# A change to a kernel

A Trainium2 kernel in Tile for eight cores. Each change is traced through the code before it is run; then its result is given, and at the end why.

## The inputs

From the reference program:

~~~python
kernel_name = 'mk_xattn_ffn_d1_seqx_r4_ca4cc9'
~~~

The reference program's inputs, by name, type and shape, before any split over the cores:

~~~text
x: bfloat16 [2, 512, 256]
ctx_1024: bfloat16 [2, 1024, 256]
L0_xattn_W_Q: bfloat16 [256, 256]
L0_xattn_b_Q: bfloat16 [256]
L0_xattn_W_K: bfloat16 [256, 256]
L0_xattn_b_K: bfloat16 [256]
L0_xattn_W_V: bfloat16 [256, 256]
L0_xattn_b_V: bfloat16 [256]
L0_xattn_W_O: bfloat16 [256, 256]
L0_xattn_b_O: bfloat16 [256]
L0_ffn_router_w: bfloat16 [8, 256]
L0_ffn_router_bias: bfloat16 [8]
L0_ffn_sw1: bfloat16 [256, 512]
L0_ffn_sw3: bfloat16 [256, 512]
L0_ffn_sw2: bfloat16 [512, 256]
L0_ffn_ew1: bfloat16 [8, 256, 256]
L0_ffn_ew2: bfloat16 [8, 256, 256]
~~~

## The kernel

This version passes the check below.

~~~python
import numpy as np
from concourse import bass, mybir
from concourse.libnrt import PhysicalAddress, get_dma_mask_from_physical, logical_to_physical_core_id
BF = mybir.dt.bfloat16
FH = mybir.dt.float16
F32 = mybir.dt.float32
I32 = mybir.dt.int32
ACT = mybir.ActivationFunctionType
ALU = mybir.AluOpType
AX = mybir.AxisListType
ET = mybir.EngineType
P = 128
Q2 = P // 2
H = 16
DK = 16
DV = DK + 1
D = 256
FK = 2 * D
FV = 2 * H * DV
GROUPS = [list(range(8))]
BOUND_SQ = (4.0 * 60.0) ** 2
def input_shard_spec():
    return {
        "x": ("core_a", ("core_b", "hbm"), None),
        "ctx_1024": ("core_a", ("core_b", "hbm"), None),
    }
def arm_phys(arm, r):
    base = arm.logical - arm.logical % 8
    phys = logical_to_physical_core_id(base + r, arm.node_id_4)
    return PhysicalAddress.from_phys(phys, node_id=arm.node_id_4)
def kernel(tc, ins, outs):
    nc = tc.nc
    out = outs[0]
    x = ins["x"][0]
    ctx = ins["ctx_1024"][0]
    W = {k: ins["L0_xattn_W_" + k] for k in "QKVO"}
    bias = {k: ins["L0_xattn_b_" + k] for k in "QKVO"}
    rw, rb = ins["L0_ffn_router_w"], ins["L0_ffn_router_bias"]
    sw1, sw3, sw2 = ins["L0_ffn_sw1"], ins["L0_ffn_sw3"], ins["L0_ffn_sw2"]
    ew1, ew2 = ins["L0_ffn_ew1"], ins["L0_ffn_ew2"]
    with (
        tc.sbuf_pool(name="sb", bufs=1) as sb,
        tc.sbuf_pool(name="wk", bufs=2) as wk,
        tc.psum_pool(name="pss", bufs=2) as pss,
        tc.psum_pool(name="psw", bufs=3) as psw,
        tc.psum_pool(name="psa", bufs=1) as psa,
    ):
        gath = [sb.tile([P, 3, D], BF, name="gath0"), sb.tile([P, 4, D], BF, name="gath1")]
        final = sb.tile([P, D], BF, name="final")
        ko = sb.tile([P, FK], BF, name="ko")
        vo = sb.tile([P, FV], BF, name="vo")
        kp = sb.tile([P, 3, FK], BF, name="kp")
        vp = sb.tile([P, 3, FV], BF, name="vp")
        body(tc, nc, sb, wk, pss, psw, psa, gath, final, ko, vo, kp, vp, x, ctx, W, bias,
             rw, rb, sw1, sw3, sw2, ew1, ew2)
        nc.sync.dma_start(out[0, 0:P, :], final[:])
        nc.scalar.dma_start(out[0, P:4 * P, :].rearrange("(r p) d -> p r d", p=P), gath[0][:])
        nc.sync.dma_start(out[1].rearrange("(r p) d -> p r d", p=P), gath[1][:])
def body(tc, nc, sb, wk, pss, psw, psa, gath, final, ko, vo, kp, vp, x, ctx, W, bias,
         rw, rb, sw1, sw3, sw2, ew1, ew2):
    order = tc.manual_schedule(engines={ET.PE, ET.Activation, ET.DVE, ET.Pool})
    with order:
        x_sb = sb.tile([P, D], BF, name="x_sb")
        ctxn = sb.tile([P, 2, D], BF, name="ctxn")
        wn = {k: sb.tile([P, 2, D], BF, name="wn" + k) for k in "QKVO"}
        def wload(eng, k):
            eng.dma_start(wn[k][:], W[k].rearrange("(n p) d -> p n d", p=P))
        bq = sb.tile([P, 2], BF, name="bq")
        bk = sb.tile([P, 2], BF, name="bk")
        nc.sync.dma_start(x_sb[:], x[:, :])
        wload(nc.scalar, "Q")
        nc.sync.dma_start(ctxn[:], ctx.rearrange("(n p) d -> p n d", p=P))
        wload(nc.scalar, "K")
        with nc.allow_non_contiguous_dma(reason="small bias columns"):
            nc.sync.dma_start(bk[:], bias["K"].rearrange("(c p) -> p c", p=P))
            nc.sync.dma_start(bq[:], bias["Q"].rearrange("(c p) -> p c", p=P))
        wload(nc.sync, "V")
        nc.scalar.preload_act_table_set("natural_log_exp_and_others")
        scr = sb.tile([P, P], BF, name="scr")
        nc.vector.memset(scr[:], 0.0)
        eps = sb.tile([P, 1], F32, name="eps")
        nc.vector.memset(eps[:], 1e-5)
        ident = sb.tile([P, P], BF, name="ident")
        nc.gpsimd.memset(ident[:], 1.0)
        nc.gpsimd.affine_select(ident[:], ident[:], pattern=[[1, P]], compare_op=ALU.is_equal,
                                fill=0.0, base=0, channel_multiplier=-1)
        hm = sb.tile([P, 8], BF, name="hm")
        nc.gpsimd.memset(hm[:], 1.0)
        nc.gpsimd.affine_select(hm[:], hm[:], pattern=[[-DK, 8]], compare_op=ALU.is_ge,
                                fill=0.0, base=0, channel_multiplier=1)
        nc.gpsimd.affine_select(hm[:], hm[:], pattern=[[DK, 8]], compare_op=ALU.is_ge,
                                fill=0.0, base=DK - 1, channel_multiplier=-1)
        hmf = sb.tile([P, 8, P], BF, name="hmf")
        nc.vector.tensor_copy(hmf[:], hm[:].unsqueeze(2).to_broadcast([P, 8, P]))
        idh = sb.tile([P, P], FH, name="idh")
        nc.gpsimd.tensor_copy(idh[:], ident[:])
        kvo_v = vo[:].rearrange("p (k h d) -> p k h d", k=2, h=H)
        nc.gpsimd.memset(kvo_v[:, :, :, DK:DV], 1.0)
        kv_cc = tc.collective(replica_groups=GROUPS, shared_outs=[kp[:], vp[:]], sems=6)
        cc = kv_cc.__enter__()
        bo_b = sb.tile([P, D], BF, name="bo_b")
        bv_b = sb.tile([P, D], BF, name="bv_b")
        nc.gpsimd.dma_start(bv_b[:], bias["V"].rearrange("(o d) -> o d", o=1).to_broadcast([P, D]))
        nc.gpsimd.dma_start(bo_b[:], bias["O"].rearrange("(o d) -> o d", o=1).to_broadcast([P, D]))
        rwn = sb.tile([8, D], BF, name="rwn")
        nc.gpsimd.dma_start(rwn[:], rw[:, :])
        rb_b = sb.tile([P, 8], BF, name="rb_b")
        nc.gpsimd.dma_start(rb_b[:], rb.rearrange("(o d) -> o d", o=1).to_broadcast([P, 8]))
        sw1_sb = sb.tile([P, 2, 512], BF, name="sw1_sb")
        sw3_sb = sb.tile([P, 2, 512], BF, name="sw3_sb")
        sw2_sb = sb.tile([P, 4, D], BF, name="sw2_sb")
        ew1_sb = sb.tile([P, 8, 2, D], BF, name="ew1_sb")
        ew2_sb = sb.tile([P, 8, 2, D], BF, name="ew2_sb")
        wload(nc.sync, "O")
        nc.sync.dma_start(sw1_sb[:], sw1.rearrange("(k p) h -> p k h", p=P))
        nc.sync.dma_start(sw3_sb[:], sw3.rearrange("(k p) h -> p k h", p=P))
        def transposes(dst, src, idt):
            nc.tensor.transpose(dst, src, idt)
        def dummy(n):
            ps = pss.tile([P, 4, P], F32, name="ps_d", tag="s")
            for _ in range(n):
                nc.tensor.matmul(ps[:], lhsT=scr[:], rhs=scr[:].unsqueeze(1).to_broadcast([P, 4, P]),
                                 start=True, stop=True)
        wT = {k: sb.tile([P, 2, D], BF, name="wT" + k) for k in "QKV"}
        def wtrans(k):
            ps = pss.tile([P, 2, D], BF, name="ps_wv", tag="s") if k == "V" else psw.tile([P, 2, D], BF, name="ps_wt", tag="w")
            for oc in range(2):
                for ic in range(2):
                    nc.tensor.transpose(ps[:, ic, oc * P:(oc + 1) * P], wn[k][:, oc, ic * P:(ic + 1) * P], ident[:])
            return ps
        dummy(6)
        st = sb.tile([P, 6], F32, name="st")
        mv = sb.tile([P, 2], F32, name="mv")
        rs = sb.tile([P, 1], F32, name="rs")
        nc.vector.bn_stats(st[:], x_sb[:])
        nc.vector.bn_aggr(mv[:], st[:])
        nc.scalar.activation(rs[:], mv[:, 1:2], ACT.Ln, bias=eps[:], scale=1.0)
        nc.scalar.activation(rs[:], rs[:], ACT.Exp, bias=0.0, scale=-0.5)
        nc.scalar.copy(wT["Q"][:], wtrans("Q")[:])
        xn = sb.tile([P, D], FH, name="xn")
        nc.vector.tensor_scalar(xn[:], x_sb[:], mv[:, 0:1], rs[:], op0=ALU.subtract, op1=ALU.mult)
        psc = psw.tile([P, 2, D], BF, name="ps_ct", tag="w")
        for ic in range(2):
            for j in range(2):
                nc.tensor.transpose(psc[:, ic, j * P:(j + 1) * P], ctxn[:, j, ic * P:(ic + 1) * P], ident[:])
        ctxT = sb.tile([P, 2, D], BF, name="ctxT")
        nc.vector.tensor_copy(ctxT[:], psc[:])
        psx = psw.tile([P, 2, P], FH, name="ps_xt", tag="w")
        for ic in range(2):
            nc.tensor.transpose(psx[:, ic, :], xn[:, ic * P:(ic + 1) * P], idh[:])
        xnT = sb.tile([P, 2, P], FH, name="xnT")
        nc.scalar.copy(xnT[:], psx[:])
        nc.vector.tensor_copy(wT["K"][:], wtrans("K")[:])
        def kproj(oc, k0, k1):
            ps = psw.tile([P, k1 - k0], F32, name="ps_k", tag="w")
            for ic in range(2):
                nc.tensor.matmul(ps[:], lhsT=wT["K"][:, ic, oc * P:(oc + 1) * P],
                                 rhs=ctxT[:, ic, k0:k1], start=ic == 0, stop=ic == 1)
            if oc == 0:
                nc.scalar.activation(ko[:, k0:k1], ps[:], ACT.Identity, bias=bk[:, 0:1], scale=1.0)
            else:
                nc.vector.tensor_scalar(ko[:, D:2 * D], ps[:], bk[:, 1:2], None, op0=ALU.add)
        qT = sb.tile([P, 2, P], BF, name="qT")
        psq = psw.tile([P, 2, P], F32, name="ps_q", tag="w")
        for oc in range(2):
            for ic in range(2):
                nc.tensor.matmul(psq[:, oc, :], lhsT=wT["Q"][:, ic, oc * P:(oc + 1) * P],
                                 rhs=xnT[:, ic, :], start=ic == 0, stop=ic == 1)
            nc.scalar.activation(qT[:, oc, :], psq[:, oc, :], ACT.Identity, bias=bq[:, oc:oc + 1], scale=1.0)
            if oc == 0:
                kproj(0, 0, P)
        qbd = sb.tile([P, 2, 2, 8, Q2], BF, name="qbd")
        def qblock(oc, a):
            qs = slice(a * Q2, a * Q2 + Q2)
            nc.vector.tensor_tensor(qbd[:, oc, a], qT[:, oc:oc + 1, qs].to_broadcast([P, 8, Q2]),
                                    hmf[:, :, qs], op=ALU.mult)
        kproj(0, P, D)
        psv_t = wtrans("V")
        qblock(0, 0)
        qblock(0, 1)
        nc.vector.tensor_copy(wT["V"][:], psv_t[:])
        qblock(1, 0)
        qblock(1, 1)
        def kslot(s):
            return ko[:] if s == 0 else kp[:, s - 1, :]
        def vslot(s):
            return (vo[:] if s == 0 else vp[:, s - 1, :]).rearrange("p (k h d) -> p k h d", k=2, h=H)
        def tile_of(s, kb, c):
            return [(c, 0), (c, 1)] if s == 0 else [(0, c), (1, c)]
        def scores(s, kb, c, split=None):
            big = pss.tile([P, 2, 8, Q2], F32, name="ps_s", tag="s")
            units = tile_of(s, kb, c)
            def kt(oc, rows):
                return kslot(s)[rows, oc * D + kb * P:oc * D + (kb + 1) * P]
            if split:
                halves = [split[0].tile([P, 8, Q2], F32, name="ps_4", tag=split[1])[:], big[:, 1]]
                pts = []
                for (oc, a), half in zip(units, halves):
                    nc.tensor.matmul(half, lhsT=kt(oc, slice(0, P)), rhs=qbd[:, oc, a], start=True, stop=True)
                for half in halves:
                    pts.append(wk.tile([P, 8, Q2], BF, name="pt4", bufs=4)[:])
                    nc.scalar.activation(pts[-1], half, ACT.Exp, bias=0.0, scale=0.25)
                return [[pt[:, 2 * j:2 * j + 2, :] for j in range(4)] for pt in pts]
            big = big[:].rearrange("p r (u h) q -> p r u h q", u=2)
            for oc, a in units:
                for r in range(2):
                    rows, hs = slice(r * 64, r * 64 + 64), slice(r * 4, r * 4 + 4)
                    u = a if s == 0 else oc
                    nc.tensor.matmul(big[:, r, u], lhsT=kt(oc, rows), rhs=qbd[rows, oc, a, hs, :], start=True, stop=True)
            pt = wk.tile([P, 2, 2, 4, Q2], BF, name="pt8", bufs=4)
            nc.scalar.activation(pt[:], big, ACT.Exp, bias=0.0, scale=0.25)
            return [[pt[:, j // 2, u, 2 * (j % 2):2 * (j % 2) + 2, :] for j in range(4)] for u in range(2)]
        def pv(s, kb, c, pts):
            vv = vslot(s)
            for (oc, a), pt in zip(tile_of(s, kb, c), pts):
                for j in range(4):
                    h = oc * 8 + 2 * j
                    nc.tensor.matmul(av[a][:, h // 2, :, :], lhsT=pt[j], rhs=vv[:, kb, h:h + 2, :],
                                     start=s == 0 and kb == 0 and h == 0, stop=s == 3 and kb == 1, skip_group_check=True)
        pend = [(0, 0, 0, scores(0, 0, 0, (psa, "a")))]
        av = [psw.tile([P, 8, 2, DV], F32, name="av0", tag="w"), psa.tile([P, 8, 2, DV], F32, name="av1", tag="a")]
        kproj(1, 0, D)
        pend.append((0, 1, 0, scores(0, 1, 0)))
        psv = psw.tile([P, 2, D], F32, name="ps_v", tag="w")
        for j in range(2):
            for ic in range(2):
                nc.tensor.matmul(psv[:, j, :], lhsT=ctxT[:, ic, j * P:(j + 1) * P],
                                 rhs=wT["V"][:, ic, :], start=ic == 0, stop=ic == 1)
        nc.vector.tensor_tensor(kvo_v[:, :, :, 0:DK], psv[:].rearrange("p j (h d) -> p j h d", h=H),
                                bv_b[:].rearrange("p (o h d) -> p o h d", o=1, h=H).to_broadcast([P, 2, H, DK]), op=ALU.add)
        xb = sb.tile([P, D], F32, name="xb")
        xbc = sb.tile([P, D], F32, name="xbc")
        xh = sb.tile([P, D], BF, name="xh")
        xl = sb.tile([P, D], BF, name="xl")
        stb = sb.tile([P, 6], F32, name="stb")
        mvb = sb.tile([P, 2], F32, name="mvb")
        cmat = sb.tile([P, 2, D], BF, name="cmat")
        woc = sb.tile([P, 2, D], FH, name="woc")
        woT = sb.tile([P, 2, D], BF, name="woT")
        rwT = sb.tile([P, 2, 8], BF, name="rwT")
        rbt = sb.tile([P, 8], F32, name="rbt")
        iota8 = sb.tile([P, 8], F32, name="iota8")
        onesv = sb.tile([P, P], BF, name="onesv")
        ones1 = sb.tile([P, P], BF, name="ones1")
        def prep_pool():
            nc.gpsimd.memset(cmat[:], -1.0 / D)
            for c in range(2):
                nc.gpsimd.affine_select(cmat[:, c, :], cmat[:, c, :], pattern=[[1, D]], compare_op=ALU.not_equal,
                                        fill=1.0 - 1.0 / D, base=-c * P, channel_multiplier=-1)
            nc.gpsimd.memset(onesv[:], 1.0 / D)
            nc.gpsimd.memset(ones1[:], 1.0)
            nc.gpsimd.iota(iota8[:], pattern=[[1, 8]], base=0, channel_multiplier=0,
                           allow_small_or_imprecise_dtypes=True)
        prep_pool()
        for arm in tc.SwitchCoreId([ET.Pool], n=512):
            rank = arm.logical % 8
            grp = rank - rank % 4
            for i, (own, peer) in enumerate(((ko, kp), (vo, vp))):
                for d in range(1, 4):
                    dst = arm_phys(arm, grp + (rank + d) % 4)
                    mask = get_dma_mask_from_physical(arm.pa.phys, dst.phys)
                    cc.remote_dma(peer[:, d - 1, :], own[:], remote_sem=cc.sems[3 * i + d - 1],
                                  pid=dst.pnc, routing_id=dst.rid, dma_engine_mask=mask)
            for i, peer in enumerate((kp, vp)):
                for s in range(3):
                    src = arm_phys(arm, grp + (rank - s - 1) % 4)
                    m = get_dma_mask_from_physical(src.phys, arm.pa.phys)
                    cc.wait_inc(cc.sems[3 * i + s], bin(m).count("1"), acquire=[peer[:, s, :]])
        kv_cc.__exit__(None, None, None)
        for g in gath:
            nc.gpsimd.memset(g[:], 0.0)
        with tc.collective(replica_groups=GROUPS, shared_outs=[g[:] for g in gath], sems=2, stream="gather") as cc:
            nc.sync.dma_start(sw2_sb[:], sw2.rearrange("(k p) h -> p k h", p=P))
            nc.gpsimd.tensor_tensor(xb[:], x_sb[:], bo_b[:], op=ALU.add)
            for s in range(3):
                nc.gpsimd.tensor_copy(ew1_sb[0:1, 0, 0, s:s + 1], vp[0:1, s, 0:1])
            nc.gpsimd.tensor_copy(ew2_sb[0:1, 0, 0, 0:1], vp[0:1, 2, 0:1])
            for t, src in ((ew1_sb, ew1), (ew2_sb, ew2)):
                nc.sync.dma_start(t[:].rearrange("p e k h -> p (e k) h"), src.rearrange("e (k p) h -> p (e k) h", p=P))
            def prep_a():
                nc.vector.bn_stats(stb[:], xb[:])
                nc.vector.bn_aggr(mvb[:], stb[:])
                nc.gpsimd.tensor_scalar(xbc[:], xb[:], mvb[:, 0:1], None, op0=ALU.subtract)
                nc.gpsimd.tensor_copy(xh[:], xbc[:])
                nc.gpsimd.tensor_tensor(xl[:], xbc[:], xh[:], op=ALU.subtract)
            pieces = {}
            wo_p = sb.tile([P, 2, 2, P], BF, name="wo_p")
            def prep_w():
                for par in range(2):
                    nc.vector.tensor_copy(wo_p[:, :, par, :].rearrange("p o (j i) -> p o j i", i=DK),
                                          wn["O"][:].rearrange("p o (j a i) -> p o j a i", a=2, i=DK)[:, :, :, par, :])
            def prep_b(jc, oc):
                if oc == 0:
                    pieces["wo"] = psw.tile([P, D], F32, name="ps_wo", tag="w")
                ps = pieces["wo"]
                nc.tensor.matmul(ps[:], lhsT=wo_p[:, oc, jc, :], rhs=cmat[:, oc, :],
                                 start=oc == 0, stop=oc == 1)
                if oc == 1:
                    nc.vector.tensor_copy(woc[:, jc, :], ps[:])
            def prep_c():
                ps = psw.tile([P, 2, 8], BF, name="ps_rw", tag="w")
                for c in range(2):
                    nc.tensor.transpose(ps[:, c, :], rwn[:, c * P:(c + 1) * P], ident[0:8, 0:8])
                nc.vector.tensor_scalar(rwT[:], ps[:], -1.0, None, op0=ALU.mult)
                nc.vector.scalar_tensor_tensor(rbt[:], iota8[:], -(2.0 ** -22), rb_b[:], op0=ALU.mult, op1=ALU.add)
            def prep_d(oc):
                if oc == 0:
                    pieces["wt"] = psw.tile([P, 2, D], BF, name="ps_wt", tag="w")
                ps = pieces["wt"]
                for jc in range(2):
                    nc.tensor.transpose(ps[:, jc, oc * P:(oc + 1) * P], wo_p[:, oc, jc, :], ident[:])
                if oc == 1:
                    nc.vector.tensor_copy(woT[:], ps[:])
            blk = sb.tile([P, P], BF, name="blk")
            kmx = sb.tile([P, 2, 5], F32, name="kmx")
            sqs = {}
            def norm_sq(s):
                w = P if s == 4 else D
                sq = wk.tile([P, 2, D], BF, name="sqn", bufs=2)
                sh = wk.tile([P, 2, P], BF, name="sqh", bufs=2)
                sqs[s] = so = wk.tile([P, 2, P // 2], BF, name="sqo", bufs=5)
                if s == 4:
                    nc.vector.tensor_copy(blk[:].rearrange("p (h i) -> p h i", h=8), hmf[:, :, 0:DK])
                    kk = qT[:]
                else:
                    kk = kslot(s).rearrange("p (a b) -> p a b", a=2)
                nc.vector.tensor_tensor(sq[:, :, 0:w], kk, kk, op=ALU.mult)
                if s == 4:
                    nc.vector.tensor_tensor(so[:], sq[:, :, 0:w // 2], sq[:, :, w // 2:w], op=ALU.max)
                else:
                    nc.vector.tensor_tensor(sh[:], sq[:, :, 0:w // 2], sq[:, :, w // 2:w], op=ALU.max)
                    nc.vector.tensor_tensor(so[:], sh[:, :, 0:w // 4], sh[:, :, w // 4:w // 2], op=ALU.max)
            def norm_max(s):
                ps = psw.tile([P, 2, P // 2], F32, name="ps_n", tag="w")
                nc.tensor.matmul(ps[:], lhsT=blk[:], rhs=sqs[s][:], start=True, stop=True)
                nc.vector.reduce_max(kmx[:, :, s], ps[:], axis=AX.X)
            okc = sb.tile([P, 2], BF, name="okc")
            oki = sb.tile([P, 1], I32, name="oki")
            km = sb.tile([P, 2], F32, name="km")
            nok = [None]
            def flag_a():
                nc.vector.reduce_max(km[:], kmx[:, :, 0:4], axis=AX.X)
                nc.vector.tensor_tensor(km[:], km[:], kmx[:, :, 4], op=ALU.mult)
                nc.vector.tensor_scalar(okc[:], km[:], BOUND_SQ, None, op0=ALU.is_le)
            def flag_b():
                ps = psw.tile([P, 1], F32, name="ps_f", tag="w")
                for c in range(2):
                    nc.tensor.matmul(ps[:], lhsT=ones1[:], rhs=okc[:, c:c + 1], start=c == 0, stop=c == 1)
                nc.vector.tensor_copy(oki[:], ps[:])
            def flag_c():
                _, (v,) = nc.values_load_multi_w_load_instructions(
                    oki[0:1, 0:1], engines=[ET.PE, ET.Activation, ET.DVE, ET.Pool, ET.SP], min_val=0, max_val=2 * P)
                nok[0] = v
            rec = [sb.tile([P, 8], F32, name=f"rec{a}") for a in range(2)]
            attn = [sb.tile([P, 8, DK], FH, name=f"attn{a}") for a in range(2)]
            attnT = [sb.tile([P, 2, Q2], FH, name=f"attnT{a}") for a in range(2)]
            def norm_a(a):
                nc.vector.reciprocal(rec[a][:], av[a][:, :, 0, DK])
                for par in range(2):
                    r = slice(par * Q2, par * Q2 + Q2)
                    nc.vector.tensor_tensor(attn[a][r], av[a][r, :, par, 0:DK],
                                            rec[a][r].unsqueeze(2).to_broadcast([Q2, 8, DK]), op=ALU.mult)
            def norm_b(a):
                ps = psw.tile([P, 2, Q2], FH, name="ps_at", tag="w")
                nc.tensor.transpose(ps[:].rearrange("p a q -> p (a q)"), attn[a][:].rearrange("p j d -> p (j d)"), idh[:])
                nc.vector.tensor_copy(attnT[a][:], ps[:])
            xcT = [sb.tile([P, 2, Q2], FH, name=f"xcT{a}") for a in range(2)]
            sq2 = [sb.tile([P, 2, Q2], BF, name=f"sq2{a}") for a in range(2)]
            xfT = [sb.tile([P, 2, Q2], FH, name=f"xfT{a}") for a in range(2)]
            rstd0 = sb.tile([P, Q2], F32, name="rstd0")
            def resid(a, xc=None):
                if xc is None:
                    xc = psw.tile([P, 2, Q2], F32, name="ps_xc", tag="w")[:]
                for part in range(2):
                    for dc in range(2):
                        nc.tensor.matmul(xc[:, dc, :], lhsT=(xh, xl)[part][:, dc * P:(dc + 1) * P],
                                         rhs=ident[:, a * Q2:(a + 1) * Q2],
                                         start=part == 0 and dc == 0, stop=False, skip_group_check=True)
                return xc
            def oproj(a, xc):
                for par in range(2):
                    for dc in range(2):
                        nc.tensor.matmul(xc[:, dc, :], lhsT=woc[:, par, dc * P:(dc + 1) * P], rhs=attnT[a][:, par, :],
                                         start=False, stop=par == 1, skip_group_check=True)
            def var_row(a, var):
                for dc in range(2):
                    nc.tensor.matmul(var, lhsT=onesv[:], rhs=sq2[a][:, dc, :], start=dc == 0, stop=dc == 1)
            def first_a(xc=None):
                pieces["xc0"] = resid(0, xc)
            def first_b():
                oproj(0, pieces["xc0"])
                nc.vector.tensor_copy(xcT[0][:], pieces["xc0"])
                nc.vector.tensor_tensor(sq2[0][:], xcT[0][:], xcT[0][:], op=ALU.mult)
            def first_c(var=None):
                if var is None:
                    var = psw.tile([P, Q2], F32, name="ps_var0", tag="w")[:]
                pieces["var0"] = var
                var_row(0, var)
            def first_d():
                nc.scalar.activation(rstd0[:], pieces["var0"], ACT.Ln, bias=eps[:], scale=1.0)
                nc.scalar.activation(rstd0[:], rstd0[:], ACT.Exp, bias=0.0, scale=-0.5)
            def first_e():
                nc.vector.tensor_tensor(xfT[0][:], xcT[0][:], rstd0[:].unsqueeze(1).to_broadcast([P, 2, Q2]), op=ALU.mult)
            seq = [(0, 0, 1), (0, 1, 1)]
            seq += [(s, kb, 0) for s in (1, 2, 3) for kb in range(2)]
            seq += [(s, kb, 1) for s in (1, 2, 3) for kb in range(2)]
            extra = {0: [(prep_w,), (norm_sq, 4)], 1: [(prep_b, 0, 0), (norm_sq, 0)], 2: [(prep_b, 0, 1)],
                     3: [(prep_b, 1, 0), (norm_sq, 1)], 4: [(prep_b, 1, 1), (norm_sq, 2)], 5: [(prep_d, 0), (norm_sq, 3)],
                     6: [(prep_d, 1)], 7: [(norm_max, 4), (prep_a,)], 8: [(norm_max, 0)], 9: [(norm_max, 1)],
                     10: [(norm_a, 0), (norm_max, 2), (norm_max, 3)], 11: [(norm_b, 0), (flag_a,), (first_a,)],
                     12: [(first_b,), (flag_b,)], 13: [(flag_c,), (first_c,), (prep_c,)]}
            for i, (s, kb, c) in enumerate(seq):
                pend.append((s, kb, c, scores(s, kb, c, (psw, "w") if i == len(seq) - 1 else None)))
                for f, *args in extra.get(i, ()):
                    f(*args)
                while len(pend) > (3 if i < 4 else 2):
                    pv(*pend.pop(0))
            first_d()
            xc = resid(1)
            while pend:
                pv(*pend.pop(0))
            norm_a(1)
            dummy(2)
            first_e()
            norm_b(1)
            x1 = sb.tile([P, D], F32, name="x1")
            pr = psa.tile([P, D], F32, name="ps_res", tag="a")
            def res(a):
                for par in range(2):
                    nc.tensor.matmul(pr[a * Q2:(a + 1) * Q2, :], lhsT=attnT[a][:, par, :], rhs=woT[:, par, :],
                                     start=par == 0, stop=par == 1)
            res(0)
            if True:
                with tc.If(nok[0] < 2 * P):
                    attn_s = sb.tile([P, H, DK], FH, name="attn_s")
                    tiles = slow_tiles(sb, pss, psw)
                    for oc in range(2):
                        with tc.For_i(0, 8) as h:
                            slow_head(nc, tiles, qbd, kslot, vslot, ident, attn_s, oc, h)
                    for par in range(2):
                        nc.vector.tensor_copy(tiles["perm"][:], attn_s[:].rearrange("p (j a) i -> p a j i", a=2)[:, par])
                        nc.tensor.transpose(tiles["tr"][:, par, :], tiles["perm"][:].rearrange("p j i -> p (j i)"), idh[:])
                        for a in range(2):
                            nc.vector.tensor_copy(attnT[a][:, par, :], tiles["tr"][:, par, a * Q2:(a + 1) * Q2])
                    first_a(tiles["s"][:, 0, 0:P].rearrange("p (c q) -> p c q", c=2))
                    first_b()
                    first_c(tiles["s"][:, 2, 0:Q2])
                    first_d()
                    first_e()
                    res(0)
            oproj(1, xc)
            res(1)
            nc.scalar.activation(sq2[1][:], xc, ACT.Square)
            nc.vector.tensor_copy(xcT[1][:], xc)
            nc.vector.tensor_tensor(x1[:], pr[:], xb[:], op=ALU.add)
            ps13 = pss.tile([P, 2, 4, P], F32, name="ps_13", tag="s")
            ph0 = pss.tile([P, 2, 4, P], F32, name="ps_h0", tag="s")
            def shared_up(pst, wsb, src, a):
                for m in range(4):
                    for c in range(2):
                        nc.tensor.matmul(pst[:, m, a * Q2:(a + 1) * Q2], lhsT=wsb[:, c, m * P:(m + 1) * P],
                                         rhs=src[a][:, c, :], start=c == 0, stop=c == 1)
            def up(e0, ph, a):
                for e in range(2):
                    for m in range(2):
                        for c in range(2):
                            nc.tensor.matmul(ph[:, 2 * e + m, a * Q2:(a + 1) * Q2],
                                             lhsT=ew1_sb[:, e0 + e, c, m * P:(m + 1) * P],
                                             rhs=xfT[a][:, c, :], start=c == 0, stop=c == 1)
            shared_up(ps13[:, 1], sw3_sb, xcT, 0)
            shared_up(ps13[:, 0], sw1_sb, xfT, 0)
            var = psw.tile([P, Q2 + 1], F32, name="ps_var", tag="w")
            var_row(1, var[:, 0:Q2])
            for a in range(2):
                for dc in range(2):
                    nc.tensor.matmul(var[a * Q2:(a + 1) * Q2, Q2:Q2 + 1], lhsT=sq2[a][:, dc, :], rhs=onesv[:, 0:1],
                                     start=dc == 0, stop=dc == 1)
            psr = psw.tile([P, 8], F32, name="ps_r", tag="w")
            for a in range(2):
                for c in range(2):
                    nc.tensor.matmul(psr[a * Q2:(a + 1) * Q2, :], lhsT=xcT[a][:, c, :], rhs=rwT[:, c, :],
                                     start=c == 0, stop=c == 1)
            rstd = sb.tile([P, Q2 + 1], F32, name="rstd")
            nc.scalar.activation(rstd[:], var[:], ACT.Ln, bias=eps[:], scale=1.0)
            nc.scalar.activation(rstd[:], rstd[:], ACT.Exp, bias=0.0, scale=-0.5)
            rcol = rstd[:, Q2:Q2 + 1]
            el = sb.tile([P, 8], F32, name="el")
            nc.scalar.activation(el[:], psr[:], ACT.Exp, bias=0.0, scale=rcol)
            nc.scalar.preload_act_table_set("gelu_and_others")
            up(0, ph0[:, 0], 0)
            up(2, ph0[:, 1], 0)
            shared_up(ps13[:, 1], sw3_sb, xcT, 1)
            nc.vector.tensor_tensor(xfT[1][:], xc, rstd[:, 0:Q2].unsqueeze(1).to_broadcast([P, 2, Q2]), op=ALU.mult)
            hts = []
            def gelu(ph):
                ht = wk.tile([P, 2, 2, P], BF, name="ht", bufs=4)
                nc.scalar.activation(ht[:].rearrange("p e m q -> p (e m) q"), ph, ACT.Gelu, bias=0.0, scale=1.0)
                hts.append(ht)
            cbb = sb.tile([P, 8, P], BF, name="cbb")
            comb = sb.tile([P, 8], BF, name="comb")
            def combs(g):
                pool, tag = ((psw, "w"), (psa, "a"))[g]
                pcb = pool.tile([P, 4, P], F32, name="ps_cb", tag=tag)[:]
                for e in range(4):
                    nc.tensor.matmul(pcb[:, e, :], lhsT=comb[:, g * 4 + e:g * 4 + e + 1].to_broadcast([P, P]),
                                     rhs=ident[:], start=True, stop=True)
                nc.scalar.copy(cbb[:, 4 * g:4 * g + 4, :], pcb)
            shared_up(ps13[:, 0], sw1_sb, xfT, 1)
            ths = sb.tile([P, 4, P], F32, name="ths")
            den, tiny = router(nc, sb, el, rbt, comb)
            nc.scalar.activation(ths[:], ps13[:, 0], ACT.Tanh, bias=0.0, scale=0.5)
            up(0, ph0[:, 0], 1)
            up(2, ph0[:, 1], 1)
            phs = [psw.tile([P, 4, P], F32, name=f"ps_h{e0}", tag="w")[:] for e0 in (4, 6)]
            def up_late(i):
                for a in range(2):
                    up(4 + 2 * i, phs[i], a)
            up_late(0)
            gelu(ph0[:, 0])
            combs(0)
            gelu(ph0[:, 1])
            hsh = sb.tile([P, 4, P], BF, name="hsh")
            def swish_a(i):
                ms = slice(2 * i, 2 * i + 2)
                nc.vector.scalar_tensor_tensor(ths[:, ms], ths[:, ms], 1.0, ps13[:, 0, ms], op0=ALU.add, op1=ALU.mult)
            def swish_b(i):
                ms = slice(2 * i, 2 * i + 2)
                nc.vector.scalar_tensor_tensor(hsh[:, ms], ths[:, ms], 0.5, ps13[:, 1, ms], op0=ALU.mult, op1=ALU.mult)
                for m in range(2 * i, 2 * i + 2):
                    nc.tensor.matmul(psh[:], lhsT=hsh[:, m, :], rhs=sw2_sb[:, m, :], start=m == 0, stop=m == 3)
            swish_a(0)
            swish_a(1)
            up_late(1)
            combs(1)
            gelu(phs[0])
            gelu(phs[1])
            rec2, gate_ops = gate_factor(nc, sb, den, tiny)
            psh = pss.tile([P, D], F32, name="ps_sh", tag="s")
            fin = pss.tile([P, D], F32, name="fin", tag="s")
            acc = sb.tile([P, D], F32, name="acc")
            for g in range(4):
                if g < 2:
                    swish_b(g)
                hc = wk.tile([P, 2, 2, P], BF, name="hc", bufs=4)
                nc.vector.tensor_tensor(hc[:], hts[g][:],
                                        cbb[:, 2 * g:2 * g + 2, :].unsqueeze(2).to_broadcast([P, 2, 2, P]), op=ALU.mult)
                if g < 3:
                    gate_ops[g]()
                else:
                    nc.vector.scalar_tensor_tensor(acc[:], psh[:], rcol, x1[:], op0=ALU.mult, op1=ALU.add)
                for e in range(2):
                    for m in range(2):
                        nc.tensor.matmul(fin[:], lhsT=hc[:, e, m, :], rhs=ew2_sb[:, 2 * g + e, m, :],
                                         start=g == 0 and e == 0 and m == 0, stop=g == 3 and e == 1 and m == 1)
            nc.vector.scalar_tensor_tensor(final[:], fin[:], rec2[:], acc[:], op0=ALU.mult, op1=ALU.add)
            for arm in tc.SwitchCoreId([ET.Pool], n=512):
                rank, dst = arm.logical % 8, arm_phys(arm, 0)
                if rank:
                    g = rank // 4
                    mask = get_dma_mask_from_physical(arm.pa.phys, dst.phys)
                    cc.remote_dma(gath[g][:, rank - 4 if g else rank - 1, :], final[:], remote_sem=cc.sems[g],
                                  pid=dst.pnc, routing_id=dst.rid, dma_engine_mask=mask)
                else:
                    cc.wait_entry_barrier(synchronizes=[])
                    for g, ranks in enumerate((range(1, 4), range(4, 8))):
                        tot = 0
                        for r in ranks:
                            m = get_dma_mask_from_physical(arm_phys(arm, r).phys, dst.phys)
                            tot += bin(m).count("1")
                        cc.wait_inc(cc.sems[g], tot, acquire=[gath[g][:]])
def router(nc, sb, el, rbt, comb):
    s = sb.tile([P, 8], F32, name="r_s")
    sel = sb.tile([P, 8], F32, name="r_sel")
    m8 = sb.tile([P, 8], F32, name="r_m8")
    sm = sb.tile([P, 8], F32, name="r_sm")
    den = sb.tile([P, 1], F32, name="r_den")
    tiny = sb.tile([P, 1], F32, name="r_tiny")
    nc.vector.tensor_scalar(s[:], el[:], 1.0, None, op0=ALU.add)
    nc.vector.reciprocal(s[:], s[:])
    nc.vector.tensor_tensor(sel[:], s[:], rbt[:], op=ALU.add)
    nc.vector.max(m8[:], sel[:])
    nc.vector.scalar_tensor_tensor(sm[:], sel[:], m8[:, 1:2], s[:], op0=ALU.is_ge, op1=ALU.mult, accum_out=den[:])
    nc.vector.tensor_scalar(sel[:], sel[:], m8[:, 1:2], None, op0=ALU.is_ge)
    nc.vector.tensor_scalar(tiny[:], den[:], 1e-9, None, op0=ALU.is_le)
    nc.vector.scalar_tensor_tensor(comb[:], sel[:], tiny[:], sm[:], op0=ALU.mult, op1=ALU.max)
    return den, tiny
def gate_factor(nc, sb, den, tiny):
    rec = sb.tile([P, 1], F32, name="r_rec")
    return rec, (
        lambda: nc.vector.tensor_scalar(den[:], den[:], 1e-9, None, op0=ALU.add),
        lambda: nc.vector.scalar_tensor_tensor(rec[:], tiny[:], 2.0, den[:], op0=ALU.mult, op1=ALU.max),
        lambda: nc.vector.reciprocal(rec[:], rec[:]),
    )
def slow_tiles(sb, pss, psw):
    return {
        "s": pss.tile([P, 4, D], F32, name="sl_s", tag="s"),
        "av": pss.tile([P, DV], F32, name="sl_av", tag="s"),
        "pT": psw.tile([P, 8, P], BF, name="sl_pTp", tag="w"),
        "tr": psw.tile([P, 2, P], FH, name="sl_tr", tag="w"),
        "mx": sb.tile([P, 1], F32, name="sl_mx"),
        "rc": sb.tile([P, 1], F32, name="sl_rc"),
        "q": sb.tile([P, 2, Q2], BF, name="sl_q"),
        "perm": sb.tile([P, 8, DK], FH, name="sl_perm"),
        "p": sb.tile([P, 8, P], BF, name="sl_p"),
        "pTs": sb.tile([P, 8, P], BF, name="sl_pT"),
    }
def slow_head(nc, t, qbd, kslot, vslot, ident, attn_s, oc, h):
    ps, pa, mx, rc, pe, pT = t["s"], t["av"], t["mx"], t["rc"], t["p"], t["pTs"]
    for a in range(2):
        nc.vector.tensor_copy(t["q"][:, a:a + 1, :], qbd[:, oc, a, bass.ds(h, 1), :])
    qh = t["q"][:].rearrange("p a q -> p (a q)")
    for s in range(4):
        nc.tensor.matmul(ps[:, s, :], lhsT=qh, rhs=kslot(s)[:, oc * D:(oc + 1) * D], start=True, stop=True)
    nc.vector.reduce_max(mx[:], ps[:].rearrange("p s k -> p (s k)"), axis=AX.X)
    nc.vector.tensor_scalar(mx[:], mx[:], -0.25, None, op0=ALU.mult)
    nc.scalar.activation(pe[:].rearrange("p b k -> p (b k)"), ps[:].rearrange("p s k -> p (s k)"), ACT.Exp,
                         bias=mx[:], scale=0.25)
    for b in range(8):
        nc.tensor.transpose(t["pT"][:, b, :], pe[:, b, :], ident[:])
    nc.vector.tensor_copy(pT[:], t["pT"][:])
    for b in range(8):
        s, kb = divmod(b, 2)
        v = vslot(s)[:, kb, oc * 8:(oc + 1) * 8, :]
        nc.tensor.matmul(pa[:], lhsT=pT[:, b, :], rhs=v[:, bass.ds(h, 1), :].rearrange("p a d -> p (a d)"),
                         start=b == 0, stop=b == 7)
    nc.vector.reciprocal(rc[:], pa[:, DK:DV])
    nc.vector.tensor_scalar(attn_s[:, oc * 8:(oc + 1) * 8, :][:, bass.ds(h, 1), :].rearrange("p a d -> p (a d)"),
                            pa[:, 0:DK], rc[:], None, op0=ALU.mult)
~~~

## The check

Each version is built for the chip and then run in the instruction-level simulator with its race detector on. The run must end, and the outputs must be finite and agree with the reference within bounds. A version can fail by a data race, a semaphore race, a deadlock, NaN or inf, wrong values, a read of memory that it has not written, or a refusal by the build. The simulator fills memory that was never written with NaN and refuses most reads of bytes that still belong to an earlier tile. Tile gives a tile its slot at its first write; tiles of one tag take their slots in the order in which the code first writes them, while other ready work may be reordered; a deadlock over slots is found when the kernel is built. The race detector takes semaphore waits and drains, with what follows from them, as order. Queue order serves between TensorE's matmuls and transposes, except in the row-tile case below; on another engine it does not order a compute instruction's write after an earlier compute instruction's read, whatever the distance. It also counts as data races, when nothing orders them, two engines on one PSUM bank and 32-partition quadrant, reads included; two matmuls from different row tiles of one tiling mode into one bank and quadrant; and two Pool instructions in which different Q7 cores both read or both write the same 16 partitions, the cores being counted from each operand's start partition. A wait on an engine's compute instruction covers its earlier compute instructions. Most reads of SBUF or PSUM bytes last written under another tensor's name are refused, padding included.

## Change 1, to the kernel above

~~~diff
--- before.py
+++ after.py
@@ -419,16 +419,25 @@
             xc = resid(1)
             while pend:
                 pv(*pend.pop(0))
-            norm_a(1)
-            dummy(2)
-            first_e()
-            norm_b(1)
+            var = psw.tile([P, Q2 + 1 + 8], F32, name="ps_var", tag="w")
             x1 = sb.tile([P, D], F32, name="x1")
             pr = psa.tile([P, D], F32, name="ps_res", tag="a")
             def res(a):
                 for par in range(2):
                     nc.tensor.matmul(pr[a * Q2:(a + 1) * Q2, :], lhsT=attnT[a][:, par, :], rhs=woT[:, par, :],
                                      start=par == 0, stop=par == 1)
+            def per_token(a):
+                rows = slice(a * Q2, (a + 1) * Q2)
+                for dc in range(2):
+                    nc.tensor.matmul(var[rows, Q2:Q2 + 1], lhsT=sq2[a][:, dc, :], rhs=onesv[:, 0:1],
+                                     start=dc == 0, stop=dc == 1)
+                for dc in range(2):
+                    nc.tensor.matmul(var[rows, Q2 + 1:], lhsT=xcT[a][:, dc, :], rhs=rwT[:, dc, :],
+                                     start=dc == 0, stop=dc == 1)
+            norm_a(1)
+            per_token(0)
+            first_e()
+            norm_b(1)
             res(0)
             if True:
                 with tc.If(nok[0] < 2 * P):
@@ -447,6 +456,7 @@
                     first_c(tiles["s"][:, 2, 0:Q2])
                     first_d()
                     first_e()
+                    per_token(0)
                     res(0)
             oproj(1, xc)
             res(1)
@@ -468,24 +478,15 @@
                                              lhsT=ew1_sb[:, e0 + e, c, m * P:(m + 1) * P],
                                              rhs=xfT[a][:, c, :], start=c == 0, stop=c == 1)
             shared_up(ps13[:, 1], sw3_sb, xcT, 0)
+            var_row(1, var[:, 0:Q2])
+            per_token(1)
             shared_up(ps13[:, 0], sw1_sb, xfT, 0)
-            var = psw.tile([P, Q2 + 1], F32, name="ps_var", tag="w")
-            var_row(1, var[:, 0:Q2])
-            for a in range(2):
-                for dc in range(2):
-                    nc.tensor.matmul(var[a * Q2:(a + 1) * Q2, Q2:Q2 + 1], lhsT=sq2[a][:, dc, :], rhs=onesv[:, 0:1],
-                                     start=dc == 0, stop=dc == 1)
-            psr = psw.tile([P, 8], F32, name="ps_r", tag="w")
-            for a in range(2):
-                for c in range(2):
-                    nc.tensor.matmul(psr[a * Q2:(a + 1) * Q2, :], lhsT=xcT[a][:, c, :], rhs=rwT[:, c, :],
-                                     start=c == 0, stop=c == 1)
             rstd = sb.tile([P, Q2 + 1], F32, name="rstd")
-            nc.scalar.activation(rstd[:], var[:], ACT.Ln, bias=eps[:], scale=1.0)
+            nc.scalar.activation(rstd[:], var[:, 0:Q2 + 1], ACT.Ln, bias=eps[:], scale=1.0)
             nc.scalar.activation(rstd[:], rstd[:], ACT.Exp, bias=0.0, scale=-0.5)
             rcol = rstd[:, Q2:Q2 + 1]
             el = sb.tile([P, 8], F32, name="el")
-            nc.scalar.activation(el[:], psr[:], ACT.Exp, bias=0.0, scale=rcol)
+            nc.scalar.activation(el[:], var[:, Q2 + 1:], ACT.Exp, bias=0.0, scale=rcol)
             nc.scalar.preload_act_table_set("gelu_and_others")
             up(0, ph0[:, 0], 0)
             up(2, ph0[:, 1], 0)
~~~

### Trace

1. The diff, hunk by hunk.
 - Hunk 1: `dummy(2)` goes (tile `ps_d`, pool `pss`, tag "s"). `var` becomes `[P, Q2 + 1 + 8]` F32 in `psw` tag "w" and is made before `norm_a(1)`. New `per_token(a)` writes `var[rows, 64:65]` and `var[rows, 65:73]`. `per_token(0)` runs between `norm_a(1)` and `first_e()`. The definitions of `x1`, `pr` and `res` come earlier.
 - Hunk 2: inside `tc.If`, `per_token(0)` is issued again after `first_e()`.
 - Hunk 3: `var_row(1, var[:, 0:Q2])` and `per_token(1)` move ahead of the `sw1_sb` matmuls. The tile `psr` goes. Ln reads `var[:, 0:Q2 + 1]`; the `el` Exp reads `var[:, Q2 + 1:]`.

2. Removed `dummy(2)`. It wrote `ps_d` from `scr`, and nothing read `ps_d`. No value goes with it, and Tile generates the waits, so none was carried by hand. Tag "s" gets one tile fewer between the last `scores` tile and `sl_s` or `ps_13`, so pressure there falls.

3. Shape of `var`. 73 F32 columns are 292 bytes, inside one 2 KiB bank. Both slices start at 4-byte multiples (byte 256 and byte 260). Each matmul has K=128 and M=64, with the output at partition 0 or 64; those are legal column-tile starts, the same as the removed lines used. The row tile is the full array, so the rule about different row tiles does not arise. `xcT` is FH with `rwT` BF, and `sq2` and `onesv` are both BF: the same operand pairs as the removed matmuls.

4. Are the operands of the first `per_token(0)` written by then? `sq2[0]` and `xcT[0]` come from `first_b`, at i=12. `rwT` comes from `prep_c`, at i=13, after `first_c`. `onesv` comes from `prep_pool`. All are traced before the call, under those names, so Tile puts read-after-write waits on PE.

5. Do the accumulation groups in one bank destroy each other? The Trainium skill's PSUM page states that the first matmul of a group clears bits, not data, over the whole bank and the written quadrants, and that a later matmul without the flag overwrites where the bit is clear.
 - `per_token(0)`: column 64, dc=0 starts and dc=1 adds; the group is closed. Then columns 65:73, dc=0 clears quadrants 0 and 1, and dc=1 adds onto freshly set bits. Column 64 keeps its data.
 - `var_row(1)`: dc=0 clears all four quadrants and writes columns 0:64; dc=1 adds there. Columns 64:73 of rows 0:64 lose their bits but keep their data, and no later matmul adds to them.
 - `per_token(1)`: rows 64:128, quadrants 2 and 3, the same two closed groups. Columns 0:64 of those rows stay as data.
 No group is open while another starts, so the sums are right.

6. Coverage before reading. Ln takes columns 0:65: 0:64 on all 128 partitions come from `var_row(1)`, and column 64 from the two `per_token` calls. Exp takes columns 65:73, rows 0:64 from a=0 and 64:128 from a=1. Every element is written under the name `var`. The readers are two ACT instructions; nothing on DVE touches this bank, and PE's last write precedes them by a Tile dependency.

7. Stale values on the slow path? If `nok` is below 256, `first_b` rewrites `xcT[0]` and `sq2[0]`, so the early column 64 and router logits would be stale. Hunk 2 repeats `per_token(0)` with starting matmuls after that rewrite, which overwrites the same rows and columns. On the fast path the early values already match the unchanged `xcT[0]`. No value goes stale.

8. Tag "w" has three slots. First writes near the change, in order: `ps_4` (i=13), `ps_var0`, `ps_rw`, `ps_xc` from `resid(1)`, `ps_var`, `ps_at`. Can `ps_var` wait for something issued behind it? The tiles before it are freed by the Exp of `ps_4`, the Ln in `first_d` and the DVE scaling in `prep_c`. All are earlier in their engines' orders than `norm_a(1)` or `per_token(0)`. `ps_xc` stays live to the `xfT[1]` multiply and `ps_var` to the `el` Exp. `ps_at` takes the third slot, freed by the `attnT[1]` copy. No cycle on this stretch.

9. Inside `tc.If`, `sl_pTp` and `sl_tr` both carry tag "w". Before the change `xc` held one slot and these two could hold the others. Now `xc` and `var` hold two, since both are used after the If, so one slot must serve both. Are the two live together? `tiles["pT"]` is written and read only in `slow_head`, whose last call is in the second `For_i`. `tiles["tr"]` is first written in the `par` loop after both loops. The slot comes at the first write, so `sl_tr` can follow `sl_pTp` once its last DVE copy is done. No instruction that releases `sl_pTp` lies behind `sl_tr`. What stays open is whether the release of a tile first written in a loop takes effect inside the If; the printed lines do not show it. Lifetimes alone give no cycle.

10. After the If: `ps_at` or `sl_tr` is done, so one slot is free. Then come `ps_h4`, `ps_cb` (g=0) and `ps_h6`. `ps_h4` can take the free slot. `ps_cb` needs `var` or `xc` released, by the `el` Exp or by the `xfT[1]` multiply. Both are issued before `up_late(0)`. `ps_h6` takes the other. With `psr` gone the pressure is lower than before.

11. Moved `var_row(1)` and `per_token(1)`: `sq2[1]` (ACT Square) and `xcT[1]` (DVE) are written just above, before the first `shared_up`. PE merely waits for them earlier, and neither producer depends on a later PE instruction. The pair of xc readers, on ACT and DVE, is unchanged and Tile serializes it by bank.

12. Forecast: no race, stale value or unwritten read follows from the lines. The riskiest new access is the first write of `sl_tr` with `var` and `xc` both holding "w" slots; it closes because the last use of `tiles["pT"]` is inside the second `For_i`, before `nc.tensor.transpose(tiles["tr"]...`. The residual risk is a slot deadlock at build there. A pass is expected.

Verdict before the run: it passes the check (chance of passing: 75 in 100).

### Result

The version deadlocked.

~~~text
concourse.bass_interp.DeadlockException: Deadlock detected!
Tile sl_pTp_6833 (needed by I-6829, BassTileConditionalBlock from kernel.py::443) is waiting for a slot of tag 'w' of pool 'psw' (bufs=3); only 2 of that tag's slots are held (by ps_var_6813, ps_xc_6792), but this control-flow block can't start until as many are free as its body uses.
If the tiles on a line above must be live at the same time, raise bufs= for their tag or give some of them another tag.
Core 0, ins I-6950, InstMatmult from kernel.py::383 deadlocked waiting for instruction I-6924, InstTensorCopy from kernel.py::453 to complete in instruction I-6950
Core 0, ins I-6950, InstMatmult from kernel.py::383 deadlocked waiting for instruction I-6829, BassTileConditionalBlock from kernel.py::443 to start in instruction I-6950
Core 0, ins I-6951, InstMatmult from kernel.py::383 deadlocked waiting for instruction I-6924, InstTensorCopy from kernel.py::453 to complete in instruction I-6951
Core 0, ins I-6951, InstMatmult from kernel.py::383 deadlocked waiting for instruction I-6950, InstMatmult from kernel.py::383 to start in instruction I-6951
Core 0, ins I-6952, InstMatmult from kernel.py::383 deadlocked waiting for instruction I-6950, InstMatmult from kernel.py::383 to start in instruction I-6952
Core 0, ins I-6953, InstMatmult from kernel.py::383 deadlocked waiting for instruction I-69
~~~

## Trying a fix

The message says that the `tc.If` block (line 443) cannot start until as many slots of tag "w" are free as its body uses. `slow_tiles` puts `sl_pTp` and `sl_tr` there, so it needs two. Tag "w" has three, and `ps_xc` and `ps_var` hold two across the block, because `oproj(1, xc)` and the `el` Exp come after it. One remains. Step 9 let the two tiles share it by lifetime, but the block reserves by count. The early `var`, written by `per_token(0)` before the If, set this off. The cut core lines are followers. The body must use one "w" slot without a third "s" slot. `sl_av` can be a slice of `sl_s`, whose scores are dead after the Exp; `sl_tr` then takes its place in tag "s", and the early `per_token(0)` stays.

~~~diff
--- before.py
+++ after.py
@@ -596,7 +596,6 @@
     return {
         "s": pss.tile([P, 4, D], F32, name="sl_s", tag="s"),
-        "av": pss.tile([P, DV], F32, name="sl_av", tag="s"),
         "pT": psw.tile([P, 8, P], BF, name="sl_pTp", tag="w"),
-        "tr": psw.tile([P, 2, P], FH, name="sl_tr", tag="w"),
+        "tr": pss.tile([P, 2, P], FH, name="sl_tr", tag="s"),
         "mx": sb.tile([P, 1], F32, name="sl_mx"),
         "rc": sb.tile([P, 1], F32, name="sl_rc"),
@@ -607,5 +606,5 @@
     }
 def slow_head(nc, t, qbd, kslot, vslot, ident, attn_s, oc, h):
-    ps, pa, mx, rc, pe, pT = t["s"], t["av"], t["mx"], t["rc"], t["p"], t["pTs"]
+    ps, pa, mx, rc, pe, pT = t["s"], t["s"][:, 0, 0:DV], t["mx"], t["rc"], t["p"], t["pTs"]
     for a in range(2):
         nc.vector.tensor_copy(t["q"][:, a:a + 1, :], qbd[:, oc, a, bass.ds(h, 1), :])
@@ -623,5 +622,5 @@
         s, kb = divmod(b, 2)
         v = vslot(s)[:, kb, oc * 8:(oc + 1) * 8, :]
-        nc.tensor.matmul(pa[:], lhsT=pT[:, b, :], rhs=v[:, bass.ds(h, 1), :].rearrange("p a d -> p (a d)"),
+        nc.tensor.matmul(pa, lhsT=pT[:, b, :], rhs=v[:, bass.ds(h, 1), :].rearrange("p a d -> p (a d)"),
                          start=b == 0, stop=b == 7)
     nc.vector.reciprocal(rc[:], pa[:, DK:DV])
~~~

The block now asks for one slot of "w", free once `attnT[1]` is copied, and two of "s", as before, both free after the last score Exp. PSUM totals do not change. The new risk is the aliased slice: `pa` overwrites scores only after `reduce_max` and the Exp, and the next head's scores follow its two readers, all under the name `sl_s`. After the If, one "w" slot is free for `ps_h4`. A second hidden fault is the main doubt. Chance of passing: 87 in 100.

The patched version passed the check.

The pass confirms that the `tc.If` block can now start, with `ps_xc` and `ps_var` still held across it. The result does not show whether the run entered the block, so the reuse of `sl_s` for `pa` and the new place of `sl_tr` are not proven apart, and the patched version was not run on a chip. The patch cures the fault for the check. It gives up the separate PSUM tile `sl_av`; every hunk of change 1 stays.

## Why change 1 failed

The deciding rule comes from the message: a control-flow block "can't start until as many are free as its body uses", whatever the lifetimes of the tiles inside it. In the passing kernel `var` was first written after the If. There `xc` alone was held at the block's entry, and the two remaining slots were exactly what the body needed.

On a chip. The build stops while the instructions are being ordered, so no program exists and nothing reaches a chip.

The trace in hindsight. Step 9 went wrong. It counted rightly that `xc` and `var` hold two slots and that "one slot must serve both", then reasoned from lifetimes: "`sl_tr` can follow `sl_pTp` once its last DVE copy is done". It assumed that the block could start with one free slot and use it twice inside, left "open" only whether the release takes effect inside the If, and closed with "Lifetimes alone give no cycle". Step 12 took that as closed ("it closes because"), though it kept a slot deadlock at build there as the residual risk.

The code showed the tight count: `bufs=3`, two "w" tiles in `slow_tiles`, and two tiles written before the If and read after it. Nothing printed beforehand states the admission rule in words; a conditional block that is scheduled as one unit makes a need for both slots at the start the case to test.

Step 10's closing claim holds for the code after the If, where `psr` is gone. At the If itself `var` is now held too, so pressure on "w" rises at that point. The run of the patched version showed no second fault.

To carry over. When a change makes a tile live across a `tc.If`, add the tiles of its tag held across the block to all tiles of that tag first written in the body, and compare the sum with `bufs`; in this run the disjoint lifetimes inside the body did not lower it.
